# A change to a kernel

A Trainium2 kernel in raw Bass for eight cores. Each change is traced through the code before it is run; then its result is given, and at the end why.

## The inputs

From the reference program:

~~~python
kernel_name = 'mk_seq_postln_d1_jaxref_1024_42c891'
def setup_inputs(seed: int = 0):
    np.random.seed(seed)
    _w = jnp.asarray
    def _L0_attn_setup():
        import jax, jax.numpy as jnp
        import numpy as np
        D_MODEL = 1024
        NUM_HEADS = 16
        HEAD_DIM = D_MODEL // NUM_HEADS
        B, L = (2, 2048)
        key = jax.random.key(seed)
        k1, k2, k3 = jax.random.split(key, 3)
        x = jax.random.normal(k1, (B, L, D_MODEL), dtype=jnp.float32)
        w_qkv = jax.random.normal(k2, (D_MODEL, 3 * D_MODEL), dtype=jnp.float32) / np.sqrt(D_MODEL)
        w_out = jax.random.normal(k3, (D_MODEL, D_MODEL), dtype=jnp.float32) / np.sqrt(D_MODEL)
        return {'x': x, 'w_qkv': w_qkv, 'w_out': w_out}
    _L0_attn_in = _L0_attn_setup()
    def _L0_ffn_setup():
        import jax, jax.numpy as jnp
        import numpy as np
        EPS = 1e-08
        def _ternary_linear(x, w):
            alpha = jnp.mean(jnp.abs(w))
            w_t = jnp.sign(w) * (jnp.abs(w) > 0.5 * alpha).astype(w.dtype)
            w_q = w + jax.lax.stop_gradient(w_t - w)
            d = x.shape[-1]
            rms = jnp.sqrt(jnp.sum(x * x, axis=-1, keepdims=True)) / jnp.sqrt(jnp.asarray(d, x.dtype))
            x_norm = x / (rms + EPS)
            return jnp.einsum('bsd,fd->bsf', x_norm, w_q)
        key = jax.random.key(seed)
        k1, k2, k3 = jax.random.split(key, 3)
        d_model, d_ff = (1024, 4096)
        B, S = (4, 4096)
        x = jax.random.normal(k1, (B, S, d_model), dtype=jnp.float32)
        w_up = jax.random.normal(k2, (d_ff, d_model), dtype=jnp.float32) * 0.02
        w_down = jax.random.normal(k3, (d_model, d_ff), dtype=jnp.float32) * 0.02
        return {'x': x, 'w_up': w_up, 'w_down': w_down}
    _L0_ffn_in = _L0_ffn_setup()
    _d = {
        "L0_attn_x": _L0_attn_in["x"],
        "L0_attn_w_qkv": _L0_attn_in["w_qkv"],
        "L0_attn_w_out": _L0_attn_in["w_out"],
        "L0_ffn_w_up": _L0_ffn_in["w_up"],
        "L0_ffn_w_down": _L0_ffn_in["w_down"],
    }
    _x0 = _d["L0_attn_x"]
    _d["L0_attn_x"] = jax.random.normal(jax.random.fold_in(jax.random.key(seed), 1), (8, 4096, 1024), dtype=_x0.dtype)
    del _x0
    return _d
~~~

## The kernel

This version passes the check below. Parts that the changes do not touch are left out, as marked.

~~~python
from collections import deque
from contextlib import ExitStack
import ml_dtypes
import numpy as np
import concourse.bass as bass
import concourse.mybir as mybir
from concourse.bass_utils import run_bass_kernel_spmd
F32 = mybir.dt.float32
BF16 = mybir.dt.bfloat16
FP8 = mybir.dt.float8e4
AF = mybir.ActivationFunctionType
ALU = mybir.AluOpType
AX = mybir.AxisListType
S = 4096
D = 1024
H = 16
FF = 4096
NP = 8
NCH = 8
NT = 32
NFB = 32
G1 = 4
G2 = NP - G1
EPS_LN = 1e-5
EPS_RMS = 1e-8
KV_SLOT = {0: 0, 1: 1, 2: 2, 3: 3, 5: 0, 6: 1, 7: 2, 4: 3}
W_ORDER = [0, 1, 2, 4, 3, 5, 6, 7]
PARKED = 4
SECOND = [5, 6, 7, 4]
NQS = 6
NPB = 5
BATCH = 1
LAG = 2
MM512, MM256, MM128 = 216.0, 112.0, 58.0
QKV_NS = 16 * MM512 + 32 * MM128
class Filler:
    def __init__(self):
        self.gens = deque()
        self.credit = 0.0
        self.done = 0.0
        self.total = 0.0
        self.later = []
    def add(self, *gens):
        self.gens.extend(gens)
    def left(self):
        return max(self.total - self.done, 0.0)
    def defer(self, pieces, fn):
        self.later.append([pieces, fn])
    def tick(self):
        for item in self.later:
            item[0] -= 1
        due = [fn for left, fn in self.later if left <= 0]
        self.later = [item for item in self.later if item[0] > 0]
        for fn in due:
            fn()
    def step(self):
        while self.gens:
            try:
                cost = next(self.gens[0])
                self.done += cost
                self.tick()
                return cost
            except StopIteration:
                self.gens.popleft()
        return None
    def pull(self, ns):
        self.credit += ns
        while self.credit > 0:
            cost = self.step()
            if cost is None:
                self.credit = 0.0
                return
            self.credit -= cost
    def finish(self):
        while self.step() is not None:
            pass
        while self.later:
            self.tick()
        self.credit = 0.0
def woven(main, every, *small):
    small = deque(small)
    for n, cost in enumerate(main):
        yield cost
        if n % every == every - 1 and small:
            yield from small.popleft()
    for gen in small:
        yield from gen
def blocks(c, js):
    rows = [(j, max(0, j - 4 * c), 0) for j in js]
    if len(js) == 2:
        rows[1] = (js[1], 3, -384)
    return rows
def bound_end(p, c):
    if p == W_ORDER[0] or (p == W_ORDER[-1] and c < 2):
        return c
    return c | 1
class Plan:
    def __init__(self):
        self.rows = []
        self.units = []
        self.fill = {}
        self.turns = [0, 0]
        self.idle = deque([0, 1])
        self.prior = {}
        self.build()
    def put(self, *row):
        self.rows.append(row)
    def take(self, *key):
        k = self.idle.popleft()
        self.turns[k] += 1
        self.fill[key] = (k, self.turns[k])
    def give(self, *key):
        self.idle.append(self.fill[key][0])
    def nth(self, *kinds):
        out = {}
        for row in self.rows:
            if row[0] in kinds:
                out[row[1:]] = len(out) + 1
        return out
    def att_units(self, pairs, c):
        units = [(j,) for j in range(4 * c + 1)]
        units += [(4 * c + 1, 4 * c + 3), (4 * c + 2,)]
        return [(p, c, js) for p in pairs for js in units]
    def build(self):
        put, take, give = self.put, self.take, self.give
        work = Filler()
        pend = deque()
        unmasked = deque()
        seen = set()
        normed_last = [None]
        slot_end, pair_end = {}, {}
        pvs = [0]
        def load_w(n, *parts):
            for part in parts:
                put("load_w", W_ORDER[n], part)
        load_w(0, 1)
        put("load_x", 0, 0)
        put("load_x", 0, 1)
        load_w(0, 0, 2)
        load_w(1, 1, 0, 2)
        for c in range(1, NCH):
            for half in range(2):
                put("load_x", c, half)
        def gemm(part, p, c):
            take(part, p, c)
            for i in range(4):
                put("gemm", part, p, c, i)
                if i < 3:
                    yield 2 * MM512
        def qkv(p, c):
            n = W_ORDER.index(p)
            self.prior["slot", p, c] = slot_end.get(KV_SLOT[p])
            yield from gemm("k", p, c)
            self.prior["sq", "k", p, c] = normed_last[0]
            put("k_out", p, c)
            if p == PARKED:
                put("park_k", c)
            give("k", p, c)
            yield 2 * MM512
            yield from gemm("q", p, c)
            self.prior["sq", "q", p, c] = normed_last[0]
            self.prior["qt", p, c] = pair_end.get(p - 2)
            put("q_out", p, c)
            give("q", p, c)
            work.defer(7, lambda: norm(p, c))
            yield 2 * MM512
            take("v", p, c)
            for t4 in range(4):
                put("v_mm", p, c, t4)
                if t4 < 3:
                    yield 8 * MM128
            if c == NCH - 1 and n + 2 < NP:
                load_w(n + 2, 1, 0, 2)
            put("v_out", p, c)
            if p == PARKED:
                put("park_v", c)
            give("v", p, c)
            yield 8 * MM128
            if p == W_ORDER[-1]:
                free_x(c)
        def norm(p, c):
            take("norm", p, c)
            put("norm", p, c)
            give("norm", p, c)
            normed_last[0] = (p, c)
            if bound_end(p, c) == c:
                work.defer(4, lambda: bound(p, c))
        def bound(p, c):
            take("bound", p, c)
            put("bound", p, c)
            give("bound", p, c)
            seen.update(("bias", p, b) for b in range(NCH)
                        if bound_end(p, b) == c)
        def emit_sc(p, c, js):
            u = len(self.units)
            self.units.append((p, c, js))
            put("sc", u)
            pend.append(u)
            if js[0] >= 4 * c:
                unmasked.append(u)
        def masks(before):
            while unmasked and unmasked[0] < before:
                put("mask", unmasked.popleft())
        def emit_pv():
            u = pend.popleft()
            masks(u + 1)
            p, c, js = self.units[u]
            put("pv", u)
            pvs[0] += 1
            if js[-1] == 4 * c + 2 and c == NCH - 1:
                slot_end[KV_SLOT[p]] = pair_end[p] = pvs[0]
            if js[-1] == 4 * c + 2:
                put("att_out", p, c)
                outs[c] += 1
                load_att()
        outs, next_att = [0] * NCH, [0, 0]
        def load_att():
            c = next_att[0]
            if c < NCH and outs[c] == NP and next_att[1] == c:
                put("load_att", c)
                next_att[0] += 1
        def drain(lag, more):
            while pend and len(pend) > lag + more * (
                    self.units[pend[0]][2][0] == 0):
                emit_pv()
        def fetch(n):
            if n < 128:
                put("wt_load", n)
        def weights():
            for n in range(3):
                fetch(n)
            yield 0.0
            for n in range(64):
                for h in range(2):
                    put("wt_abs", n, h)
                    if h == 1:
                        fetch(n + 3)
                    yield 680.0
            take("thr")
            put("thr")
            give("thr")
            yield 800.0
            for t in range(64):
                for h in range(2):
                    put("wt_neg", t, h)
                    yield 400.0
                    put("wt_ter", t, h)
                    if h == 0:
                        yield 720.0
                put("wt_store", t)
                fetch(t + 67)
                yield 720.0
        side = weights()
        side_credit = [0.0]
        def side_pull(ns):
            side_credit[0] += ns
            while side_credit[0] > 0.0:
                cost = next(side, None)
                if cost is None:
                    return
                side_credit[0] -= cost
        def free_x(c):
            if c < 2:
                put("load_wo", c)
                return
            for _ in side:
                pass
            if c == 2:
                for i in range(4):
                    put("load_xr", i)
            if c < 4:
                put("load_up", 2 * c - 4, c)
                put("load_up", 2 * c - 3, c)
            else:
                put("load_dn", c - 4)
        entries = [(c, p) for c in range(NCH) for p in SECOND]
        def load_q(m):
            if m < len(entries):
                put("load_q", m, *entries[m], len(self.units) if m >= NQS else 0)
        full = sum(4 * c + 2.5 for c in range(NCH))
        order = [(p, c) for c in range(NCH) for p in W_ORDER[:2]]
        order += [(p, c) for p in W_ORDER[2:] for c in range(NCH)]
        side_pace = 64 * 3600.0 / (G1 * full * 0.92 - 45.0)
        work.add(*[qkv(*x) for x in order])
        work.total = len(order) * QKV_NS
        to_do = G1 * full + 2.5 * G2
        first = [(p, c, self.att_units([p], c)) for p in range(G1)
                 for c in range(NCH)]
        for p, c, units in first:
            while ("bias", p, c) not in seen:
                work.step()
            if p == G1 - 1 and c == NCH - 1:
                while ("q_out", 7, 1) not in self.rows:
                    work.step()
                for m in range(4, NQS):
                    load_q(m)
                units = self.att_units(SECOND, 0) + units
            elif p == G1 - 1 and c == NCH - 2:
                while ("bias", 7, 0) not in seen:
                    work.step()
                put("unpark", 0)
                for m in range(4):
                    load_q(m)
            for n in range(0, len(units), BATCH):
                batch = units[n:n + BATCH]
                wide = 0.0
                for unit in batch:
                    emit_sc(*unit)
                    last = unit[2] == (4 * unit[1] + 2,)
                    wide += 0.5 if last else 1.0
                    if last and unit[0] >= G1:
                        load_q(SECOND.index(unit[0]) + NQS)
                masks(len(self.units) - len(batch))
                rate = work.left() / max(to_do, 1.0)
                if p == 0 and c < 5:
                    rate = max(rate, 2 * QKV_NS / (4 * c + 2.5))
                to_do -= wide
                work.pull(rate * wide)
                if p > 0 or c >= 4:
                    side_pull(side_pace * wide)
                drain(LAG, 3 - BATCH)
        work.finish()
        while pend:
            emit_pv()
        put("unpark", 1)
        put("unpark", 2)
        def att_trans(c):
            def tile(tt):
                take("trans", c, tt)
                put("trans", c, tt)
                if tt == 3:
                    next_att[1] += 1
                    load_att()
                put("trans_out", c, tt)
                give("trans", c, tt)
                yield 8 * MM128
            return [tile(tt) for tt in range(4)]
        def proj(i):
            for h in range(2):
                take("proj", i, h)
                for half in range(2):
                    put("proj", i, h, half)
                    if half == 0:
                        yield 4 * MM512
                put("proj_out", i, h)
                give("proj", i, h)
                yield 4 * MM512
            put("ln1", i)
            def normed():
                put("normed", i)
                seen.add(("xn", i))
            work.defer(6, normed)
        def xn_trans(i):
            while ("xn", i) not in seen:
                work.tick()
            take("xn_trans", i)
            put("xn_trans", i)
            give("xn_trans", i)
            yield 8 * MM128
        def up(s):
            for g in range(16):
                take("up", s, g)
                put("up", s, g)
                give("up", s, g)
                if g == 0:
                    while pend:
                        emit_pv()
                n = 8 * s + g // 2 + 4
                if g % 2 == 1 and n < 128:
                    put("load_up", n, None)
        def sums(s):
            take("sums", s)
            put("sums", s)
            give("sums", s)
            yield 60.0
        def down(i):
            for h in range(2):
                take("down", i, h)
                for f in range(8):
                    put("down", i, h, f)
                    if f < 7:
                        yield 4 * MM512
                put("down_out", i, h)
                give("down", i, h)
                yield 4 * MM512
            put("ln2", i)
            def normed():
                put("final", i)
                if i + 4 < NT:
                    put("load_xr", i + 4)
            work.defer(4, normed)
        todo = deque(u for c in range(1, NCH)
                     for u in self.att_units(SECOND, c))
        filler = [0.0, 0.0] + [
            32 * MM512 + 16 * MM128 + (s % 2 == 0) * 32 * MM128
            + (s > 2) * (60 + 128 * MM512) for s in range(2, 16)]
        share = len(todo) / sum(filler)
        owed = 0.0
        for s in range(2, 19):
            gens, late = [], []
            half = s - 2
            prev = s - 3
            trans = []
            if s % 2 == 0 and 0 <= half < 16:
                trans = att_trans(half // 2)
            if 0 <= prev < 16:
                gens.append(woven(down(2 * prev), 3, sums(prev), *trans))
            else:
                gens += trans
            if 0 <= half < 16:
                gens += [proj(2 * half), proj(2 * half + 1)]
                trans = [xn_trans(2 * half), xn_trans(2 * half + 1)]
            else:
                trans = []
            if 0 <= prev < 16:
                gens.append(woven(down(2 * prev + 1), 5, *trans))
            else:
                late = trans
            work.add(*gens)
            if s < 16:
                owed += share * filler[s]
                count = 2 * round(owed / 2) if s < 15 else len(todo)
                owed -= count
                units = [todo.popleft() for _ in range(count)]
                pace = filler[s] / len(units)
                if s == 2:
                    pace *= 2.0
                for n in range(0, len(units), 2):
                    for p, c, js in units[n:n + 2]:
                        emit_sc(p, c, js)
                        if js == (4 * c + 2,):
                            load_q(4 * c + SECOND.index(p) + NQS)
                    work.pull(pace * len(units[n:n + 2]))
                    drain(LAG, 1)
                work.add(*late)
            work.finish()
            if 0 <= half < 16:
                up(half)
class Waits:
    def __init__(self, engine):
        self.engine = engine
        self.met = {}
    def wait_ge(self, sem, value):
        if value > self.met.get(sem.name, 0):
            self.met[sem.name] = value
            self.engine.wait_ge(sem, value)
def turn(sems, n):
    return sems[n % len(sems)], 16 * (n // len(sems) + 1)
def build_program():
    nc = bass.Bass("TRN2", target_bir_lowering=False)
    x_h = nc.dram_tensor("x", [S, D], F32, kind="ExternalInput")
    xt_h = nc.dram_tensor("xt", [NCH, 128, 8 * 512], F32, kind="ExternalInput")
    wqkv_h = nc.dram_tensor("w_qkv", [NP, 3, 128, 1024], F32,
                            kind="ExternalInput")
    wout_h = nc.dram_tensor("w_out", [D, D], F32, kind="ExternalInput")
    wup_h = nc.dram_tensor("w_up", [NFB, 128, 1024], F32, kind="ExternalInput")
    wdn_h = nc.dram_tensor("w_down", [NFB, 128, 1024], F32,
                           kind="ExternalInput")
    out_h = nc.dram_tensor("out", [S, D], F32, kind="ExternalOutput")
    att_h = nc.dram_tensor("att_s", [S, D], BF16)
    q_h = nc.dram_tensor("q_s", [G2, 128, S], BF16)
    k_h = nc.dram_tensor("k_s", [128, S], BF16)
    v_h = nc.dram_tensor("v_s", [128, NT * 130], BF16)
    wup8_h = nc.dram_tensor("wup8_s", [128, NFB * 1024], FP8)
    wdn8_h = nc.dram_tensor("wdn8_s", [128, NFB * 1024], FP8)
# ... lines 466 to 474 left out
    pw_h = nc.inline_tensor(np.tile(np.array([[0.5, -0.5, -1.0]],
                                             np.float32), (128, 1)), "pw")
    ctx = ExitStack()
    def sb(stack, name, shape, dtype):
        return stack.enter_context(nc.sbuf_tensor(name, shape, dtype))
# ... lines 480 to 484 left out
    def power(k, n):
        return bass.AP(pw, k, [[3, 128], [0, n]])
# ... lines 487 to 494 left out
    pb = sb(ctx, "pb", [128, NPB, 2, 512], BF16)
    qs = sb(ctx, "qs", [128, NQS, 512], BF16)
    ast = sb(ctx, "ast", [128, 2, 4, 128], BF16)
    park = ExitStack()
# ... lines 499 to 502 left out
    one = ExitStack()
    xT = sb(one, "xT", [128, NCH, 8, 512], BF16)
    qt = sb(one, "qt", [128, 2, S], BF16)
    wq = sb(one, "wq", [128, 2, 3, 8, 128], BF16)
# ... lines 507 to 530 left out
    def keys(p, c, j, h):
        if p == PARKED and c == 0:
            return k0[64 * h:64 * h + 64, 128 * j:128 * j + 128]
        return kt[64 * h:64 * h + 64, KV_SLOT[p], 128 * j:128 * j + 128]
    def values(p, c, j, h):
        if p == PARKED and c == 0:
            return v0[:, j, 65 * h:65 * h + 65]
        return vs[:, KV_SLOT[p], j, 65 * h:65 * h + 65]
    sc = [ctx.enter_context(nc.psum_tensor(f"sc{i}", [128, 2, 512], F32))
          for i in range(2)]
    pv = ctx.enter_context(nc.psum_tensor("pv", [128, 2, 512], F32))
    mm = [ctx.enter_context(nc.psum_tensor(f"mm{i}", [128, 512], F32))
          for i in range(2)]
    mmb = [m.bitcast(BF16) for m in mm]
    def sem(name):
        return ctx.enter_context(nc.semaphore(name))
    def sem_ring(name, n):
        return [sem(f"{name}{i}") for i in range(n)]
# ... lines 549 to 563 left out
    const_in = sem("const_in")
    x_in = sem_ring("x_in", 16)
    wq_in = sem_ring("wq_in", 6)
    q_out = sem_ring("q_out", 2)
    ast_out = sem_ring("ast_out", 2)
    wr_in = sem_ring("wr_in", 3)
    ter_out = sem_ring("ter_out", 2)
    qs_in = sem_ring("qs_in", NQS)
    kpk_out, vpk_out = sem_ring("kpk_out", 2), sem_ring("vpk_out", 2)
    k_in, v_in = sem_ring("k_in", 3), sem_ring("v_in", 3)
# ... lines 574 to 576 left out
    up_in = sem_ring("up_in", 4)
    xr_in = sem_ring("xr_in", 4)
    y_out = sem_ring("y_out", 4)
    plan = Plan()
    rows, units, fill, prior = plan.rows, plan.units, plan.fill, plan.prior
    PART = {"q": 0, "k": 1, "v": 2}
    n_w = {key: n - 1 for key, n in plan.nth("load_w").items()}
    n_qst = {key: n - 1 for key, n in plan.nth("q_out").items()
             if key[0] >= G1}
    n_qst = {key: i for i, key in enumerate(n_qst)}
    n_att = plan.nth("att_out")
    n_bias = plan.nth("bound")
    bias_order = list(n_bias)
    n_kx = {}
    for row in rows:
        if row[0] == "norm" and row[2] > 0:
            n_kx[row[1:]] = len(n_kx) + 1
    n_sq = {}
    for row in rows:
        if row[0] in ("k_out", "q_out"):
            n_sq[row[0][0], row[1], row[2]] = len(n_sq) + 1
    pv_at = {units[row[1]]: n + 1 for n, row in
             enumerate(r for r in rows if r[0] == "pv")}
    mask_at, exp_at = {}, {}
    for row in rows:
        if row[0] == "mask":
            mask_at[row[1]] = len(mask_at) + 1
    def att_end(p):
        return pv_at[p, NCH - 1, (4 * NCH - 2,)]
    def unparked(sems, c, j):
        return sems[0 if c == 0 else 1 if j < 8 else 2], 16
    with ctx, two, nc.Block("main") as block:
        @block.tensor
        def _(e):
            w = Waits(e)
            atts = 0
            for row in rows:
                kind = row[0]
                if kind == "gemm":
                    part, p, c, i = row[1:]
                    k, n = fill[part, p, c]
                    if i == 0:
                        w.wait_ge(*turn(wq_in, n_w[p, PART[part]]))
                        w.wait_ge(emptied[k], n - 1)
                    wt = wq[:, W_ORDER.index(p) % 2]
                    for ch in (2 * i, 2 * i + 1):
                        w.wait_ge(*turn(x_in, 2 * c + ch // 4))
                        ins = e.matmul(mm[k][:], wt[:, PART[part], ch, :],
                                       xT[:, c, ch, :], start=(ch == 0),
                                       stop=(ch == 7))
                    if i == 3:
                        ins.then_inc(filled[k], 1)
                elif kind == "v_mm":
                    p, c, t4 = row[1:]
                    k, n = fill["v", p, c]
                    if t4 == 0:
                        w.wait_ge(*turn(wq_in, n_w[p, 2]))
                        w.wait_ge(emptied[k], n - 1)
                    wt = wq[:, W_ORDER.index(p) % 2]
                    for ch in range(8):
                        ins = e.matmul(mm[k][:, 128 * t4:128 * t4 + 128],
                                       xT[:, c, ch, 128 * t4:128 * t4 + 128],
                                       wt[:, 2, ch, :], start=(ch == 0),
                                       stop=(ch == 7))
                    if t4 == 3:
                        ins.then_inc(filled[k], 1)
                elif kind == "norm":
                    p, c = row[1:]
                    k, n = fill["norm", p, c]
                    w.wait_ge(const_in, 80)
                    w.wait_ge(sq_done, n_sq["q", p, c])
                    w.wait_ge(emptied[k], n - 1)
                    for v in range(8):
                        ins = e.matmul(
                            mm[k][:, 2 * v:2 * v + 2],
                            sqb[:, v // 4,
                                128 * (v % 4):128 * (v % 4) + 128],
                            bass.AP(blk, 0, [[128, 128], [64, 2]]),
                            start=True, stop=True)
                    ins.then_inc(filled[k], 1)
                elif kind == "bound":
                    p, c = row[1:]
                    k, n = fill["bound", p, c]
                    col = p * NCH + c
                    kn, nn = fill["norm", p, c]
                    w.wait_ge(emptied[kn], nn)
                    if c > 0:
                        w.wait_ge(kx_done, n_kx[p, c])
                    w.wait_ge(emptied[k], n - 1)
                    for v in range(4):
                        ins = e.matmul(
                            mm[k][:, 128 * v:128 * v + 128],
                            bass.AP(kqx, 4 * col + v,
                                    [[256, 128], [0, 128]]),
                            idn[:], start=True, stop=True)
                    ins.then_inc(filled[k], 1)
                elif kind == "thr":
                    k, n = fill["thr",]
                    w.wait_ge(const_in, 80)
                    w.wait_ge(thr_done, 1)
                    w.wait_ge(emptied[k], n - 1)
                    e.matmul(mm[k][:, 0:2], onef[:], thr[:, 0:2], start=True,
                             stop=True).then_inc(filled[k], 1)
                elif kind == "sc":
                    u = row[1]
                    p, c, js = units[u]
                    if p < G1:
                        q = qt[:, p % 2, 512 * c:512 * c + 512]
                        k, n = fill["q", p, c]
                        w.wait_ge(emptied[k], n)
                    else:
                        m = 4 * c + SECOND.index(p)
                        q = qs[:, m % NQS]
                        w.wait_ge(*turn(qs_in, m))
                    if p == PARKED:
                        w.wait_ge(*unparked(k_in, c, js[-1]))
                    else:
                        k, n = fill["k", p, js[-1] // 4]
                        w.wait_ge(emptied[k], n)
                    w.wait_ge(exp_done, u - 1)
                    for j, r, shift in blocks(c, js):
                        for h in range(2):
                            ins = e.matmul(
                                sc[u % 2][:, h, 128 * r + shift:512 + shift],
                                keys(p, c, j, h),
                                q[64 * h:64 * h + 64, 128 * r:512], start=True,
                                stop=True, tile_position=(64 * h, 0))
                    ins.then_inc(sc_done, 1)
                elif kind == "pv":
                    u = row[1]
                    p, c, js = units[u]
                    if u in mask_at:
                        w.wait_ge(masked, mask_at[u])
                    else:
                        w.wait_ge(exp_done, u + 1)
                    if p == PARKED:
                        w.wait_ge(*unparked(v_in, c, js[-1]))
                    else:
                        k, n = fill["v", p, js[-1] // 4]
                        w.wait_ge(emptied[k], n)
                    if js[0] == 0:
                        w.wait_ge(att_done, atts)
                    tail = [4 * c, 4 * c + 1, 4 * c + 2, 4 * c + 2]
                    for j, r, shift in blocks(c, js):
                        for h in range(2):
                            for s in range(r, 4):
                                ins = e.matmul(
                                    pv[:, h, 66 * s:66 * s + 65],
                                    pb[:, u % NPB, h, 128 * s + shift:
                                       128 * s + shift + 128],
                                    values(p, c, j, h),
                                    start=(j == 0 and s == 0),
                                    stop=(j == tail[s]), skip_group_check=True)
                    ins.then_inc(pv_done, 1)
                elif kind == "att_out":
                    atts += 1
                elif kind == "trans":
# ... lines 734 to 736 left out
                    w.wait_ge(att_in, 16 * (c + 1))
                    for ch in range(8):
                        ins = e.transpose(mmb[k][:, 128 * ch:128 * ch + 128],
                                          atto[:, tt, 128 * ch:128 * ch + 128],
                                          idn[:])
                    ins.then_inc(filled[k], 1)
                elif kind == "proj":
                    i, h, half = row[1:]
                    k, n = fill["proj", i, h]
                    if half == 0:
                        w.wait_ge(emptied[k], n - 1)
                        ka, na = fill["trans", i // 4, i % 4]
                        w.wait_ge(emptied[ka], na)
                        for c in range(2):
                            w.wait_ge(wo_in[c], 16)
                    for ch in range(4 * half, 4 * half + 4):
                        ins = e.matmul(
                            mm[k][:],
                            aT[:, ch, 128 * (i % 4):128 * (i % 4) + 128],
                            wo[:, ch, 512 * h:512 * h + 512], start=(ch == 0),
                            stop=(ch == 7))
                    if half == 1:
                        ins.then_inc(filled[k], 1)
                elif kind == "xn_trans":
                    i = row[1]
                    k, n = fill["xn_trans", i]
                    w.wait_ge(emptied[k], n - 1)
                    w.wait_ge(xn_done, i + 1)
                    for ch in range(8):
                        ins = e.transpose(mmb[k][:, 128 * ch:128 * ch + 128],
                                          xn[:, i % 2, 128 * ch:128 * ch + 128],
                                          idn[:])
                    ins.then_inc(filled[k], 1)
                elif kind == "up":
                    s, g = row[1:]
# ... lines 772 to 777 left out
                    for b in range(2):
                        for ch in range(8):
                            ins = e.matmul(mm[k][:, 256 * b:256 * b + 256],
                                           wup8[:, (2 * g + b) % 16, ch, :],
                                           xnT[:, ch, :], start=(ch == 0),
                                           stop=(ch == 7))
                    ins.then_inc(filled[k], 1)
                elif kind == "sums":
                    s = row[1]
# ... lines 787 to 789 left out
                    for t in range(2):
                        ins = e.matmul(mm[k][:, t:t + 1],
                                       acc[:, 128 * t:128 * t + 128],
                                       onef[:, 0:1], start=True, stop=True)
                    ins.then_inc(filled[k], 1)
                elif kind == "down":
                    i, h, f = row[1:]
# ... lines 797 to 799 left out
                    for fb in range(4 * f, 4 * f + 4):
                        kg, ng = fill["up", i // 2, fb // 2]
                        w.wait_ge(emptied[kg], ng)
                        w.wait_ge(dn_in[fb // 8], 16)
                        ins = e.matmul(
                            mm[k][:],
                            hT[:, fb, 128 * (i % 2):128 * (i % 2) + 128],
                            wdn8[:, fb, 512 * h:512 * h + 512],
                            start=(fb == 0), stop=(fb == NFB - 1))
                    if f == 7:
                        ins.then_inc(filled[k], 1)
        @block.vector
        def _(e):
# ... lines 813 to 817 left out
            e.memset(bass.AP(vpk, 64, [[2 * 4 * 130, 128], [65, 2 * 4 * 2]]),
                     1.0).then_inc(ones_set, 1)
            for row in rows:
                kind = row[0]
                if kind == "k_out":
# ... lines 823 to 830 left out
                    else:
                        if prior["slot", p, c] is not None:
                            w.wait_ge(pv_done, prior["slot", p, c])
                        dst = kt[:, KV_SLOT[p], 512 * c:512 * c + 512]
                    e.tensor_copy(dst, mm[k][:]).then_inc(emptied[k], 1)
                elif kind == "q_out":
                    p, c = row[1:]
                    k, n = fill["q", p, c]
                    w.wait_ge(filled[k], n)
                    if p < G1:
                        if prior["qt", p, c] is not None:
                            w.wait_ge(pv_done, prior["qt", p, c])
                        dst = qt[:, p % 2, 512 * c:512 * c + 512]
                    else:
                        i = n_qst[p, c]
                        if i >= 2:
                            w.wait_ge(*turn(q_out, i - 2))
                            old = [x for x in n_qst if n_qst[x] == i - 2][0]
                            w.wait_ge(sq_done, n_sq["q", old[0], old[1]])
                        dst = qst[:, i % 2]
                    e.tensor_copy(dst, mm[k][:]).then_inc(emptied[k], 1)
                elif kind == "v_out":
                    p, c = row[1:]
# ... lines 854 to 1017 left out
                elif kind == "normed":
# ... lines 1019 to 1026 left out
                    else:
                        for a in (1, 2):
                            w.wait_ge(*turn(q_out, len(n_qst) - a))
                        w.wait_ge(sq_done, len(n_sq))
                        k, n = fill["norm", W_ORDER[-1], NCH - 1]
                        w.wait_ge(filled[k], n)
# ... lines 1033 to 1107 left out
        def _(e):
            w = Waits(e)
            for row in rows:
                kind = row[0]
                if kind == "sc":
# ... lines 1113 to 1118 left out
                    if u >= NPB:
                        w.wait_ge(pv_done, pv_at[units[u - NPB]])
                    e.activation(pb[:, u % NPB, :, off:512],
                                 sc[u % 2][:, :, off:512], AF.Exp,
                                 bias=bias[:, col:col + 1], scale=0.125
                                 ).then_inc(exp_done, 1)
                elif kind == "up":
# ... lines 1126 to 1131 left out
                    e.activation(
                        hT[:, 2 * g:2 * g + 2, :].rearrange("p a n -> p (a n)"),
                        mm[k][:], AF.Gelu).then_inc(emptied[k], 1)
        @block.gpsimd
        def _(e):
            w = Waits(e)
            links = 0
            for row in rows:
                kind = row[0]
                if kind == "load_w":
# ... lines 1142 to 1146 left out
                    e.dma_start(
                        wq[:, n % 2, part],
                        wqkv_h[p, part].rearrange("p (c n) -> p c n", n=128)
                    ).then_inc(turn(wq_in, n_w[p, part])[0], 16)
                elif kind == "load_x":
                    c, half = row[1:]
                    e.dma_start(
                        xT[:, c, 4 * half:4 * half + 4],
                        xt_h[c, :, 2048 * half:2048 * half + 2048]
                        .rearrange("p (c n) -> p c n", n=512)
                    ).then_inc(x_in[2 * c + half], 16)
                elif kind in ("k_out", "q_out"):
                    p, c = row[1:]
# ... lines 1160 to 1244 left out
        def _(e):
# ... lines 1246 to 1249 left out
            for row in rows:
                kind = row[0]
                if kind == "q_out":
                    p, c = row[1:]
                    if p >= G1:
# ... lines 1255 to 1257 left out
                        e.dma_start(q_h[p - G1, :, 512 * c:512 * c + 512],
                                    qst[:, i % 2]
                                    ).then_inc(turn(q_out, i)[0], 16)
                elif kind == "att_out":
                    p, c = row[1:]
# ... lines 1263 to 1298 left out
                elif kind == "unpark":
# ... lines 1300 to 1306 left out
                    else:
                        w.wait_ge(pv_done, att_end(G1 - 1))
                        kd = kt[:, KV_SLOT[PARKED], 128 * a:128 * b]
                        vd = vs[:, KV_SLOT[PARKED], a:b]
# ... lines 1311 to 1314 left out
                elif kind == "load_q":
                    m, c, p, done = row[1:]
                    w.wait_ge(*turn(q_out, n_qst[p, c]))
                    if done > 0:
                        w.wait_ge(sc_done, done)
# ... lines 1320 to 1382 left out
_NC_CACHE = {}
def kernel(L0_attn_x, L0_attn_w_qkv, L0_attn_w_out, L0_ffn_w_up,
# ... lines 1385 to 1390 left out
    B = x.shape[0]
# ... lines 1392 to 1411 left out
~~~

## The check

Each version is built for the chip and then run in the instruction-level simulator with its race detector on. The run must end, and the outputs must be finite and agree with the reference within bounds. A version can fail by a data race, a semaphore race, a deadlock, NaN or inf, wrong values, a read of memory that it has not written, or a refusal by the build. The simulator fills memory that was never written with NaN and refuses most reads of bytes that still belong to an earlier tile. The race detector takes semaphore waits and drains, with what follows from them, as order. Queue order serves between TensorE's matmuls and transposes, except in the row-tile case below; on another engine it does not order a compute instruction's write after an earlier compute instruction's read, whatever the distance. It also counts as data races, when nothing orders them, two engines on one PSUM bank and 32-partition quadrant, reads included; two matmuls from different row tiles of one tiling mode into one bank and quadrant; and two Pool instructions in which different Q7 cores both read or both write the same 16 partitions, the cores being counted from each operand's start partition. A wait on an engine's compute instruction covers its earlier compute instructions. Most reads of SBUF or PSUM bytes last written under another tensor's name are refused, padding included.

## Change 1, to the kernel above

~~~diff
--- before.py
+++ after.py
@@ -29,7 +29,7 @@
 SECOND = [5, 6, 7, 4]
 NQS = 6
 NPB = 5
-BATCH = 1
+BATCH = 2
 LAG = 2
 MM512, MM256, MM128 = 216.0, 112.0, 58.0
 QKV_NS = 16 * MM512 + 32 * MM128
@@ -143,10 +143,10 @@
                 put("load_x", c, half)
         def gemm(part, p, c):
             take(part, p, c)
-            for i in range(4):
+            for i in range(8):
                 put("gemm", part, p, c, i)
-                if i < 3:
-                    yield 2 * MM512
+                if i < 7:
+                    yield MM512
         def qkv(p, c):
             n = W_ORDER.index(p)
             self.prior["slot", p, c] = slot_end.get(KV_SLOT[p])
@@ -156,26 +156,26 @@
             if p == PARKED:
                 put("park_k", c)
             give("k", p, c)
-            yield 2 * MM512
+            yield MM512
             yield from gemm("q", p, c)
             self.prior["sq", "q", p, c] = normed_last[0]
             self.prior["qt", p, c] = pair_end.get(p - 2)
             put("q_out", p, c)
             give("q", p, c)
-            work.defer(7, lambda: norm(p, c))
-            yield 2 * MM512
+            work.defer(14, lambda: norm(p, c))
+            yield MM512
             take("v", p, c)
-            for t4 in range(4):
-                put("v_mm", p, c, t4)
-                if t4 < 3:
-                    yield 8 * MM128
+            for i in range(8):
+                put("v_mm", p, c, i)
+                if i < 7:
+                    yield 4 * MM128
             if c == NCH - 1 and n + 2 < NP:
                 load_w(n + 2, 1, 0, 2)
             put("v_out", p, c)
             if p == PARKED:
                 put("park_v", c)
             give("v", p, c)
-            yield 8 * MM128
+            yield 4 * MM128
             if p == W_ORDER[-1]:
                 free_x(c)
         def norm(p, c):
@@ -184,7 +184,7 @@
             give("norm", p, c)
             normed_last[0] = (p, c)
             if bound_end(p, c) == c:
-                work.defer(4, lambda: bound(p, c))
+                work.defer(8, lambda: bound(p, c))
         def bound(p, c):
             take("bound", p, c)
             put("bound", p, c)
@@ -284,41 +284,46 @@
         work.add(*[qkv(*x) for x in order])
         work.total = len(order) * QKV_NS
         to_do = G1 * full + 2.5 * G2
-        first = [(p, c, self.att_units([p], c)) for p in range(G1)
-                 for c in range(NCH)]
-        for p, c, units in first:
+        first = [unit for p in range(G1) for c in range(NCH)
+                 for unit in (self.att_units(SECOND, 0)
+                              if (p, c) == (G1 - 1, NCH - 1) else [])
+                 + self.att_units([p], c)]
+        def ready(p, c):
             while ("bias", p, c) not in seen:
                 work.step()
-            if p == G1 - 1 and c == NCH - 1:
+            if p == SECOND[0] and ("load_q", 4, *entries[4], 0) not in self.rows:
                 while ("q_out", 7, 1) not in self.rows:
                     work.step()
                 for m in range(4, NQS):
                     load_q(m)
-                units = self.att_units(SECOND, 0) + units
-            elif p == G1 - 1 and c == NCH - 2:
+            elif (p, c) == (G1 - 1, NCH - 2) and (
+                    "unpark", 0) not in self.rows:
                 while ("bias", 7, 0) not in seen:
                     work.step()
                 put("unpark", 0)
                 for m in range(4):
                     load_q(m)
-            for n in range(0, len(units), BATCH):
-                batch = units[n:n + BATCH]
-                wide = 0.0
-                for unit in batch:
-                    emit_sc(*unit)
-                    last = unit[2] == (4 * unit[1] + 2,)
-                    wide += 0.5 if last else 1.0
-                    if last and unit[0] >= G1:
-                        load_q(SECOND.index(unit[0]) + NQS)
-                masks(len(self.units) - len(batch))
-                rate = work.left() / max(to_do, 1.0)
-                if p == 0 and c < 5:
-                    rate = max(rate, 2 * QKV_NS / (4 * c + 2.5))
-                to_do -= wide
-                work.pull(rate * wide)
-                if p > 0 or c >= 4:
-                    side_pull(side_pace * wide)
-                drain(LAG, 3 - BATCH)
+        for n in range(0, len(first), BATCH):
+            batch = first[n:n + BATCH]
+            for p, c, js in batch:
+                ready(p, c)
+            wide = 0.0
+            for unit in batch:
+                emit_sc(*unit)
+                last = unit[2] == (4 * unit[1] + 2,)
+                wide += 0.5 if last else 1.0
+                if last and unit[0] >= G1:
+                    load_q(SECOND.index(unit[0]) + NQS)
+            masks(len(self.units) - len(batch))
+            p, c = batch[0][:2]
+            rate = work.left() / max(to_do, 1.0)
+            if p == 0 and c < 5:
+                rate = max(rate, 2 * QKV_NS / (4 * c + 2.5))
+            to_do -= wide
+            work.pull(rate * wide)
+            if p > 0 or c >= 4:
+                side_pull(side_pace * wide)
+            drain(LAG, 3 - BATCH)
         work.finish()
         while pend:
             emit_pv()
@@ -619,26 +624,26 @@
                         w.wait_ge(*turn(wq_in, n_w[p, PART[part]]))
                         w.wait_ge(emptied[k], n - 1)
                     wt = wq[:, W_ORDER.index(p) % 2]
-                    for ch in (2 * i, 2 * i + 1):
-                        w.wait_ge(*turn(x_in, 2 * c + ch // 4))
-                        ins = e.matmul(mm[k][:], wt[:, PART[part], ch, :],
-                                       xT[:, c, ch, :], start=(ch == 0),
-                                       stop=(ch == 7))
-                    if i == 3:
+                    w.wait_ge(*turn(x_in, 2 * c + i // 4))
+                    ins = e.matmul(mm[k][:], wt[:, PART[part], i, :],
+                                   xT[:, c, i, :], start=(i == 0),
+                                   stop=(i == 7))
+                    if i == 7:
                         ins.then_inc(filled[k], 1)
                 elif kind == "v_mm":
-                    p, c, t4 = row[1:]
+                    p, c, i = row[1:]
+                    t4, half = divmod(i, 2)
                     k, n = fill["v", p, c]
-                    if t4 == 0:
+                    if i == 0:
                         w.wait_ge(*turn(wq_in, n_w[p, 2]))
                         w.wait_ge(emptied[k], n - 1)
                     wt = wq[:, W_ORDER.index(p) % 2]
-                    for ch in range(8):
+                    for ch in range(4 * half, 4 * half + 4):
                         ins = e.matmul(mm[k][:, 128 * t4:128 * t4 + 128],
                                        xT[:, c, ch, 128 * t4:128 * t4 + 128],
                                        wt[:, 2, ch, :], start=(ch == 0),
                                        stop=(ch == 7))
-                    if t4 == 3:
+                    if i == 7:
                         ins.then_inc(filled[k], 1)
                 elif kind == "norm":
                     p, c = row[1:]
~~~

### Trace

1. The hunks in order.
 - `BATCH` goes from 1 to 2, so `drain(LAG, 3 - BATCH)` goes from allowance 2 to 1 (rings `pb`, `sc`).
 - `gemm` puts 8 rows of one matmul each.
 - `v_mm` puts 8 rows of four matmuls each; the `defer` counts double to 14 and 8 (`mm`, `sqb`).
 - The attention list is flattened, and `ready` takes over the stepping, `unpark` 0 and early `load_q` rows.
 - The TensorE branches decode the new indices (`x_in`, `wq_in`, `filled`).

2. Does the finer `gemm` keep its sum? Row i does channel i, with `start=(i == 0)`, `stop=(i == 7)` and `filled[k]` at i = 7. Its x wait is `2 * c + i // 4`: for c = 0, i = 3 gives x_in[0] and i = 4 gives x_in[1]; for c = 7, i = 7 gives x_in[15]. `load_x` increments exactly those. The weight wait and `emptied[k]` stay at i = 0. This reproduces the old chain.

3. Does splitting `v_mm` break accumulation in the shared bank? `divmod(i, 2)` gives i = 0: t4 0, ch 0-3; i = 1: t4 0, ch 4-7; i = 2: t4 1, ch 0-3; i = 7: t4 3, ch 4-7. The Trainium skill's PSUM page says a start clears the bits of the whole bank and quadrants, so a start inside another open group would lose its sum. Here t4 1 starts only after t4 0 received its ch 7. Matmuls slipped between rows go to `sc`, `pv` or the other `mm` tensor, because `take` removed this one from `idle`. Closed by the sequential t4 order.

4. Can `take` find `idle` empty? `gens[0]` holds one buffer at most, since qkv gives k before taking q and q before v. `norm`, `bound` and `thr` take and give within one call. Two buffers suffice.

5. Does `norm` still precede the next `k_out`, which would replace the squares? A qkv is now 24 pieces. The q_out piece is tick 1, v rows 0-6 are ticks 2-8, v_out is 9, and the next k rows 0-4 are 10-14. The norm is therefore put after k row 4. That pair's `k_out` comes in the step of tick 17. Then `normed_last` names this norm and `prior["sq", "k", ...]` records it. The old numbers were 7 against tick 9. The bound follows at tick 22, after q row 4 and before q_out; formerly tick 11, after q row 1. The order of events is kept.

6. Is `pb` deep enough for BATCH 2? The exp of u waits for the pv of u-5. `drain` leaves at most 2 pending, or 3 when the head has js[0] == 0. Two more scores make 5 pending, u-4 to u, so the pv of u-5 is an earlier row. Formerly the bound was 4 plus 1, also 5. For `sc`, unit u waits `exp_done >= u - 1`, meaning exp u-2 is finished; it shares sc[u % 2], and that exp needs the pv of u-7, earlier still. No circular wait.

7. Masks: `masks(len(self.units) - len(batch))` puts those before the batch, and `emit_pv` calls `masks(u + 1)` first. Each diagonal unit's mask row precedes its pv, whose `masked` wait uses `mask_at`. The DVE mask branch is among the left-out lines; its row follows the unit's sc row.

8. Batches now cross (p, c) boundaries. Sizes are 4c+3: 3, 7, ..., 31, so a pair has 136 and four pairs 544; with 12 units of SECOND at c = 0, 556, even. Batch 2 is (0,0,(2,)) with (0,1,(0,)). `ready(0,0)` then `ready(0,1)` run before either score, so every `bound` row precedes its use. In a middle trip, (0,7) meets (1,0), whose bias was put long before. The final batch is two units of (3,7).

9. The special rows: unit counts before (3,7) total 513, so unit 512, the last of (3,6), pairs with (5,0,(0,)). `ready(5,0)` steps until ("q_out",7,1), then puts load_q 4 and 5. Row 4 is ("load_q",4,1,5,0), since entries[4] is (1,5) and m < 6 gives done 0; the membership test matches it, so it is put once. `unpark` 0 and load_q 0-3 come with the first (3,6) unit, earlier. Slots 0-5 are all loaded for the first time.

10. Reuse of `qs`: after the last unit of (5,0), `load_q(6)` reuses slot 0 with done = `len(self.units)`, which includes that score just appended. It waits q_out of (7,1), whose row is earlier by step 9. Entries 7, 8 and 9 are (1,4), (2,5), (2,6), also stored earlier. Closed by `w.wait_ge(sc_done, done)`.

11. Can stepping ahead overwrite `qt` under a live reader? With 64 qkv over 538 of width, about 12.4 are done when pair 0 reaches c = 5, and about 21 at its end. So q_out(2,0) to roughly (2,4) may be put with `prior["qt"]` None, since `pair_end[0]` is not yet set. Each writes only columns of its own c in qt[:,0]. Scores of (0,0) to (0,4) are earlier TensorE instructions than the gemm whose `filled[k]` the copy waits on, and a wait on an engine's compute instruction covers its earlier compute instructions. Pair 3 over pair 1 (32.7 against about 35) is alike.

12. Can `kt` and `vs` slots be overwritten early? Pair 5 takes slot 0 from qkv 40 while pair 0 ended near 21. Pair 6 takes slot 1 from 48, against 35. Pair 7 takes slot 2 from 56, against about 49 for pair 2's end. The forced steps in `ready` for (7,0) occur inside pair 3, after pair 2's pvs, so `slot_end` is set and k_out waits on `pv_done`. One unit of earlier stepping does not cross these margins.

13. The stage after the loop is unchanged: `work.finish()`, all pvs, then `unpark` 1 and 2, the latter path waiting on `att_end(G1 - 1)`. The waits of load_w, load_wo and load_att lie in left-out lines; `fill` keys and the emission order of their rows relative to v_mm and att_out are kept, so nothing printed turns against them.

14. Forecast: no fault was found. The riskiest new access is the exp into `pb[:, u % NPB]` with two scores issued together, closed by its `pv_done` wait on unit u-5, which step 6 shows is always emitted earlier. The unseen waits on aliased storage leave a small remainder. A pass is expected.

Verdict before the run: it passes the check (chance of passing: 87 in 100).

### Result

The version passed the check. It also gave the right result on a Trainium2 chip.

## Why change 1 passed

A near version deadlocked:

~~~text
DeadlockException: Deadlock detected!
simulate(): machine quiescent with 5 timeline(s) still parked — deadlock:
  Core 0: PE waits for SP, SP waits for PE.
  Core 0: PE is stuck at I-10403 (EventSemaphore, just before kernel.py:704): qs_in4 (Sem166) is 0 and must be >= 16. SP I-34520 (DMACopy, kernel.py:1325) would add 16, but comes 1 instruction after I-34519, where SP is stuck; 3 more instructions would add to it.
  Core 0: SP is stuck at I-34519 (EventSemaphore, just before kernel.py:1325): sc_done (Sem102) is 556 and must be >= 563. PE I-10406 (Matmult, kernel.py:704) would add 1, but comes 3 instructions after I-10403, where PE is stuck; 531 more instructions would add to it.
[cut]
~~~

From that version to this one:

~~~diff
--- before.py
+++ after.py
@@ -292,5 +292,5 @@
             while ("bias", p, c) not in seen:
                 work.step()
-            if p == SECOND[0] and ("q_out", 7, 1) not in self.rows:
+            if p == SECOND[0] and ("load_q", 4, *entries[4], 0) not in self.rows:
                 while ("q_out", 7, 1) not in self.rows:
                     work.step()
~~~

The easiest place to break was the guard in `ready`. Before, the `load_q(4)` and `load_q(5)` block ran unconditionally, once, for pair 3, c = 7. In the flattened list `ready` runs for every unit, so a guard must give "once". The passing line asks for the row being made: `("load_q", 4, *entries[4], 0) not in self.rows`. It is absent at the first unit of pair 5, so both loads are put, and present afterwards.

The near version asked `("q_out", 7, 1) not in self.rows`. Projection work runs ahead: (3,6) already forces the bias of (7,0), about qkv 57.5 of 64 by estimate, and its 26.5 of width pulls about 2.5 qkv more, past q_out(7,1) near 57.7. The guard was then false and neither load was put.

The message fits. PE wants `qs_in4` at 16, which by `turn` is entry 4, while its value is 0. The next SP load on that slot is entry 10, whose `done` is 563: the 556 first-stage units plus the 7 of (5,1). Those 7 scores are the ones waiting for entry 4, so PE and SP wait on each other. The rule comes from the code: a wait on a ring slot needs its own load in the plan, ahead of any load waiting for that reader.

The trace in hindsight. Step 9 decided it: the membership test names the row that is put, so it fires exactly once. Step 10 rests on it for the reuse of the slots.

Step 9 is false in "`ready(5,0)` steps until ("q_out",7,1)": the near run's missing entry 4 shows that row was already present, so the inner loop takes no step. That is the very state in which the near guard failed, and the trace did not notice it. Step 14 named `pb` as riskiest; the near run failed at the `qs` load. Step 8 is false in "(0,7) meets (1,0)": by its own count a pair has 136 units, an even number, so with batches of two that boundary falls between two batches; nothing else rests on it.

The result settles for these inputs the margins estimated in steps 11 and 12. Steps 7 and 13 left the DVE mask branch and some load waits to unprinted lines; the simulator pass covers them for its run, and the chip's right result is a separate fact.

To carry over. When a once-only block moves into a function called for every unit, check that its guard tests the very row the block emits, not a precondition that work running ahead may already have met.
